# A change to a kernel

A Trainium2 kernel in raw Bass. Each change is traced through the code before it is run; then its result is given, and at the end why.

## The inputs

The reference program's inputs, by name, type and shape:

~~~text
x: float32 [1, 128, 128]
ctx_1024: float32 [1, 2048, 128]
mask_Bx1x1xS2_if1: int32 [1, 1, 1, 2048]
L0_xattn_w_sim: float32 [384]
L0_xattn_b_sim: float32 [1]
L0_xattn_W_qv: float32 [512, 128]
L0_xattn_b_qv: float32 [128]
L0_attn_Wq: float32 [128, 128]
L0_attn_bq: float32 [128]
L0_attn_Wk: float32 [128, 128]
L0_attn_bk: float32 [128]
L0_attn_Wv: float32 [128, 128]
L0_attn_bv: float32 [128]
L0_attn_Wo: float32 [128, 128]
L0_attn_bo: float32 [128]
L0_ffn_q_w: float32 [128, 128]
L0_ffn_q_b: float32 [128]
L0_ffn_k_w: float32 [128, 64]
L0_ffn_k_b: float32 [64]
L0_ffn_v_w: float32 [128, 64]
L0_ffn_v_b: float32 [64]
L0_ffn_o_w: float32 [128, 128]
L0_ffn_o_b: float32 [128]
L0_ffn_router_w: float32 [128, 8]
L0_ffn_router_b: float32 [8]
L0_ffn_w1: float32 [8, 128, 256]
L0_ffn_b1: float32 [8, 256]
L0_ffn_w2: float32 [8, 256, 128]
L0_ffn_b2: float32 [8, 128]
L1_xattn_Wq: float32 [128, 128]
L1_xattn_bq: float32 [128]
L1_xattn_Wk: float32 [128, 128]
L1_xattn_bk: float32 [128]
L1_xattn_Wv: float32 [128, 128]
L1_xattn_bv: float32 [128]
L1_xattn_Wo: float32 [128, 128]
L1_xattn_bo: float32 [128]
L1_attn_qkv_weight: float32 [384, 128]
L1_attn_proj_weight: float32 [128, 128]
L1_attn_proj_bias: float32 [128]
L1_ffn_q_nw: float32 [255, 128]
L1_ffn_q_nb: float32 [255]
L1_ffn_q_w1: float32 [256, 128, 16]
L1_ffn_q_b1: float32 [256, 16]
L1_ffn_q_w2: float32 [256, 16, 128]
L1_ffn_q_b2: float32 [256, 128]
L1_ffn_k_nw: float32 [255, 128]
L1_ffn_k_nb: float32 [255]
L1_ffn_k_w1: float32 [256, 128, 16]
L1_ffn_k_b1: float32 [256, 16]
L1_ffn_k_w2: float32 [256, 16, 128]
L1_ffn_k_b2: float32 [256, 128]
L1_ffn_v_nw: float32 [255, 128]
L1_ffn_v_nb: float32 [255]
L1_ffn_v_w1: float32 [256, 128, 16]
L1_ffn_v_b1: float32 [256, 16]
L1_ffn_v_w2: float32 [256, 16, 128]
L1_ffn_v_b2: float32 [256, 128]
L1_ffn_f_nw: float32 [255, 128]
L1_ffn_f_nb: float32 [255]
L1_ffn_f_w1: float32 [256, 128, 16]
L1_ffn_f_b1: float32 [256, 16]
L1_ffn_f_w2: float32 [256, 16, 128]
L1_ffn_f_b2: float32 [256, 128]
L2_xattn_W_q: float32 [128, 128]
L2_xattn_W_k: float32 [128, 128]
L2_xattn_W_v: float32 [128, 128]
L2_xattn_W_o: float32 [128, 128]
L2_xattn_b_o: float32 [128]
L2_attn_Wqkv: float32 [384, 128]
L2_attn_Wout: float32 [128, 128]
L2_attn_Wpos: float32 [16, 4]
L2_attn_coeffs: float32 [4, 101]
L2_ffn_ln1_scale: float32 [128]
L2_ffn_ln1_bias: float32 [128]
L2_ffn_w_qkv: float32 [128, 384]
L2_ffn_b_qkv: float32 [384]
L2_ffn_w_attnproj: float32 [128, 128]
L2_ffn_b_attnproj: float32 [128]
L2_ffn_ln2_scale: float32 [128]
L2_ffn_ln2_bias: float32 [128]
L2_ffn_w_gate: float32 [128, 8]
L2_ffn_b_gate: float32 [8]
L2_ffn_w_fc: float32 [8, 128, 512]
L2_ffn_b_fc: float32 [8, 512]
L2_ffn_w_fcproj: float32 [8, 512, 128]
L2_ffn_b_fcproj: float32 [8, 128]
L3_xattn_w_kv: float32 [128, 2048]
L3_xattn_w_q: float32 [128, 1024]
L3_xattn_w_out1: float32 [1024, 128]
L3_xattn_w_out2: float32 [128, 128]
L3_xattn_gamma: float32 [128]
L3_attn_Wq: float32 [128, 128]
L3_attn_Wk: float32 [128, 128]
L3_attn_Wv: float32 [128, 128]
L3_attn_Wm1: float32 [32, 128]
L3_attn_bm1: float32 [32]
L3_attn_Wm2: float32 [16, 32]
L3_attn_bm2: float32 [16]
L3_attn_Wproj: float32 [128, 128]
L3_attn_Wfc: float32 [512, 128]
L3_attn_Wcp: float32 [128, 512]
L3_ffn_conf_w: float32 [8, 128]
L3_ffn_conf_b: float32 [8]
L3_ffn_gate_w: float32 [8, 512, 128]
L3_ffn_up_w: float32 [8, 512, 128]
L3_ffn_down_w: float32 [8, 128, 512]
L3_ffn_wealth: float32 [8]
~~~

## The kernel

This version passes the check below. Parts that the changes do not touch are left out, as marked.

~~~python
from contextlib import ExitStack
import numpy as np
import concourse.bass as bass
from concourse import mybir
F32 = mybir.dt.float32
BF16 = mybir.dt.bfloat16
F32R = mybir.dt.float32r
I32 = mybir.dt.int32
ALU = mybir.AluOpType
ACT = mybir.ActivationFunctionType
AX = mybir.AxisListType
P = 128
CTX = 2048
KT_N = CTX // P
BANK = 512
NB = CTX // BANK
H = 16
E = 8
LEAVES = 256
NODES = LEAVES - 1
DEPTH = 8
LW = 16
LEAF1 = LW * P + LW
LEAF = LEAF1 + LW * P + P
WARM = 30
EPS = 1e-5
HIDDEN = -2.0 ** 99
PAIRS = H // 2
PW = 18
VW = PAIRS * PW
QUADS = H // 4
# ... lines 32 to 37 stand in the diff
         ("flip", P), ("hm32", 4), ("hm32m", 4), ("strip", 2 * P - 8),
# ... lines 39 to 43 left out
ROWS = [("b_sim", 1), ("w1", P), ("l0x_b", P), ("l0a_bq", P), ("l0a_bk", P), ("l0a_bv", P), ("l0a_bo", P),
# ... lines 45 to 64 left out
class Steps:
    def __init__(self, sem):
        self.sem, self.order, self.value, self.taken = sem, [], {}, 0
    def plan(self, *names):
        for n in names:
            assert n not in self.value, n
            self.order.append(n)
            self.value[n] = len(self.order)
    def at(self, name):
        return self.value[name]
    def now(self, name):
        assert self.order[self.taken] == name, (self.order[self.taken], name)
        self.taken += 1
        return 1
def build(nc, dram, out, scratch):
    ctx = ExitStack()
    with ctx:
        def sb(name, shape, dt=F32):
            return ctx.enter_context(nc.sbuf_tensor(name, shape, dt))
        def sem(name):
            return ctx.enter_context(nc.semaphore(name))
        ps = ctx.enter_context(nc.psum_tensor("banks", [P, 8, BANK], F32))
        tiles = {n: sb("p_" + n, [P, width(PACKS[n])]) for n in ("first", "const", "cols", "w_a")}
        rows_t = sb("p_rows", [P, width(ROWS)])
        REG = 8192
        region_at = -(-nc.sbuf_base // 32) * 32
# ... lines 91 to 96 stand in the diff
        probsT_at = -(-nc.sbuf_base // 32) * 32
        probsT = sb("probsT", [P, 4, BANK])
# ... lines 99 to 101 left out
        xnT = sb("xnT", [P, P])
# ... lines 103 to 112 left out
        one = sb("one", [P, P])
# ... lines 114 to 124 left out
        seen = sb("seen", [P, 4])
# ... lines 126 to 136 left out
        shared = sb("shared", [P, 16 * P])
# ... lines 138 to 140 left out
        at = {}
        for n, pack in (*((n, PACKS[n]) for n in tiles), ("rows", ROWS)):
            base = rows_t if n == "rows" else tiles[n]
            o = 0
            for name, w in pack:
                at[name if n != "w_a" else "w_" + name] = base[:, o:o + w]
                o += w
        def inside(base, pack):
            o = base
            for name, w in PACKS[pack]:
# ... lines 151 to 157 stand in the diff
        inside(0, "w_l2f")
        inside(inside(w_b_at, "w_b"), "w_c")
        inside(0, "w_l3f")
        inside(2 * REG, "w_l3d")
# ... lines 162 to 165 left out
        keys_r = {"l1x": over("keys_l1x", [P, 4, CTX], region_at + 4 * REG),
# ... lines 167 to 174 left out
        weights_lo = over("weights_lo", [P, KT_N, 2, P], region_at + 4 * 2 * CTX)
        w_vo = region[:, 2 * REG + 3 * CTX:3 * REG]
        b2rows = sbq[:, 8 * P:]
        ident = at["ident"]
        T, V, A, G = (Steps(sem(n)) for n in ("tensor_steps", "vector_steps", "scalar_steps", "gpsimd_steps"))
        PS, PU, PV, PX = (Steps(sem(n)) for n in ("peak_scores", "turned_scores", "weighed_units", "turned_shifts"))
        VM, VL, VQ, VO = (Steps(sem(n)) for n in ("peaks_found", "quad_peaks", "shifts_placed", "quads_taken"))
# ... lines 182 to 190 stand in the diff
        linked = {"v": 0, "a": 0, "g": 0}
# ... lines 192 to 209 left out
        def mm(o, lhsT, rhs, start=True, stop=True):
            return nc.tensor.matmul(o, lhsT, rhs, start=start, stop=stop)
        def tr(o, i, n=P):
            return nc.tensor.transpose(o, i, ident[0:n, 0:n])
        def bc(ap, axis, shape):
# ... lines 215 to 221 stand in the diff
                    load("keys_" + tag, keys_r[tag][32 * part:32 * part + 32, t, :].bitcast(F32), src)
# ... lines 223 to 235 stand in the diff
            load("first", tiles["first"][:, :], dram["first"])
            load("mask", keysT[96:97, :].bitcast(I32), dram["mask"])
            load("cols", tiles["cols"][:, :], dram["cols"])
            load("ctxT", ctxT[:, :], dram["ctxT"])
            load("rows", rows_t[:, :], dram["rows"].partition_broadcast(P))
            load("ctx", values, dram["ctx"])
            load("w_a", tiles["w_a"][:, :], dram["w_a"])
# ... lines 243 to 259 stand in the diff
            sp.wait_ge(V.sem, V.at("l1f.x"))
            hankel = bass.AP(scratch.tensor, 0, [[1, P], [255, H], [1, P]])
            load("bias", biases.rearrange("p (h t) -> p h t", h=H), hankel)
            sp.wait_ge(V.sem, V.at("l2x.o"))
            load("ctx2", values[:, :, 0:P], dram["ctx"])
            load("l2f_b2", b2rows, dram["l2f_b2"].partition_broadcast(P))
            sp.wait_ge(T.sem, T.at(("l3x", "pv", H // 2 - 1, 3)))
            load("w_l3f", region[:, 0:REG], dram["w_l3f"])
            sp.wait_ge(T.sem, T.at(("l3x", "w", H - 1)))
            load("w_l3d", region[:, 2 * REG:2 * REG + width(W_L3D)], dram["w_l3d"])
        def keep(n, bank):
            for _ in range(n):
                mm(ps[:, bank, 0:P], identb[:, :], identb[:, :])
# ... lines 273 to 275 left out
        def norm_vector(dve, tag, src, eps=EPS):
# ... lines 277 to 279 left out
            dve.wait_ge(G.sem, G.at(tag + ".rstd"))
            nc.vector.tensor_scalar(xn[:, :], src, mv[:, 0:1], mv[:, 3:4], ALU.subtract,
                                    ALU.mult).then_inc(V.sem, V.now(tag + ".xn"))
        def norm_gpsimd(pool, tag):
            pool.wait_ge(V.sem, V.at(tag + ".var"))
            nc.gpsimd.tensor_tensor(mv[:, 3:4], mv[:, 2:3], half[:, 0:1], ALU.pow).then_inc(G.sem, G.now(tag + ".rstd"))
# ... lines 286 to 288 left out
        def turn_tensor(pe, tag, src, ready, bank=7, n=P):
            pe.wait_ge(V.sem, V.at(ready))
            tr(ps[0:n, bank, 0:P], src, P).then_inc(T.sem, T.now(tag + ".turned"))
        def turn_vector(dve, tag, dst, bank=7, n=P):
            dve.wait_ge(T.sem, T.at(tag + ".turned"))
            nc.vector.tensor_copy(dst[0:n, :], ps[0:n, bank, 0:P]).then_inc(V.sem, V.now(tag + ".T"))
# ... lines 295 to 337 left out
        def evacuated(eng, tag, g, c):
            steps = A if c < SCALAR_TURNS else V
            eng.wait_ge(steps.sem, steps.at((tag, "e", g, c)))
        def ctx_tensor(pe, tag, nh, score, weigh_tile, last=None):
            def scores(h, *quarters):
                if h == nh:
                    return
                for b in quarters:
                    n = NB * h + b - RING
                    if n >= 0:
                        pe.wait_ge(A.sem, A.at((tag, "x", n // NB, n % NB)))
# ... lines 349 to 380 left out
        def evacuate(eng, tag, g, c):
            eng.wait_ge(T.sem, T.at((tag, "t", g, c)))
            if g:
                eng.wait_ge(T.sem, T.at((tag, "pv", g - 1, c)))
            if c < SCALAR_TURNS:
                nc.scalar.copy(probsT[:, c, :], ps[:, 5 + c % 2, :]).then_inc(A.sem, A.now((tag, "e", g, c)))
# ... lines 387 to 405 left out
        def ctx_scalar(act, tag, nh, scale):
            for g in range(nh):
# ... lines 408 to 410 left out
                for b in QUARTERS:
                    nc.scalar.activation(probs[:, g % 2, b * BANK:(b + 1) * BANK], ring(g, b), ACT.Exp,
                                         bias=nmax[:, g:g + 1], scale=scale,
# ... lines 414 to 416 left out
        def sums_vector(dve, tag, nh, dst):
            dve.wait_ge(A.sem, A.at((tag, "x", nh - 1, NB - 1)))
# ... lines 419 to 427 left out
        def taken(eng, tag, g):
            steps = A if g % 2 else V
            eng.wait_ge(steps.sem, steps.at((tag, "e", g)))
        def heads_tensor(pe, tag, base, q, k, wv):
            for bank, o in ((4, q), (5, k)):
                for t in range(4):
                    m = mm(ps[:, bank, t * P:(t + 1) * P], base[:, o + 8 * t:o + 8 * t + P], xnT[:, :])
                m.then_inc(T.sem, T.now(tag + (".q" if bank == 4 else ".k")))
            mm(ps[:, 6, 0:P], xnT[:, :], wv).then_inc(T.sem, T.now(tag + ".v"))
        def biases_tensor(bank):
            for i in range(4):
                rows = 64 if i < 2 else P
                m = mm(ps[:, bank, 4 * i:4 * i + 4], (pick4 if i < 2 else pick8)[0:rows, :], own_bias[0:rows, i, :])
            m.then_inc(T.sem, T.now("biases"))
        def self_tensor(pe, tag, first=None):
# ... lines 443 to 475 left out
        def self_vector(dve, tag, scale):
            for g in range(4):
# ... lines 478 to 485 left out
                nc.vector.tensor_tensor(probs[:, 1, g * BANK:(g + 1) * BANK].rearrange("p (h t) -> p h t", h=4), s,
                                        bc(nmax[:, 4 * g:4 * g + 4], 2, [P, 4, P]),
                                        ALU.subtract).then_inc(V.sem, V.now((tag, "sub", g)))
# ... lines 489 to 492 left out
            nc.vector.tensor_copy(probs[:, 1, 0:BANK], U).then_inc(V.sem, V.now(tag + ".gathered"))
# ... lines 494 to 511 left out
        def queries_scalar(act, tag, which, scale=1.0):
# ... lines 513 to 518 left out
            for t in range(4):
                m = nc.scalar.activation(qT4[:, t, :], ps[:, 4, t * P:(t + 1) * P], ACT.Identity,
                                         bias=spread_bias[:, which, t:t + 1])
# ... lines 522 to 528 left out
            vl(dve, nc.vector.tensor_tensor(small2[:, :], small2[:, :], at["before"], ALU.mult))
# ... lines 530 to 570 left out
        def moe_scalar(act, tag, func, bias):
            for g in range(tag_groups[tag]):
# ... lines 573 to 578 left out
                else:
                    if g >= 2:
                        act.wait_ge(T.sem, T.at((tag, "o", g - 2)))
                    for j in range(4):
                        m = nc.scalar.activation(probs[:, 1, o + j * P:o + (j + 1) * P], ps[:, g % 2, j * P:(j + 1) * P],
                                                 func, bias=bias[:, 4 * g + j:4 * g + j + 1])
# ... lines 585 to 600 left out
            nc.gpsimd.memset(vaug[:, 0:H * 9], 1.0).then_inc(G.sem, G.now("const"))
# ... lines 602 to 612 left out
            nc.vector.tensor_scalar(keys_r["l1x"][96:97, 0, :], z, seen[96:97, 1:2], HIDDEN, ALU.mult,
                                    ALU.mult).then_inc(V.sem, V.now("mask.row"))
            loaded(dve, "rows")
            nc.vector.tensor_tensor(xb[:, :], xs[:, x_at["l0x"], :], at["l0x_b"], ALU.add)
            vl(dve, nc.vector.tensor_tensor_reduce(tC[:, :], xn[:, :], at["w1"], 1.0, 0.0, ALU.mult, ALU.add,
                                                   small4[:, 0:1]))
# ... lines 619 to 634 left out
        def l0x():
# ... lines 636 to 659 left out
                pe.wait_ge(G.sem, G.at("const"))
# ... lines 661 to 691 left out
                dve.wait_ge(G.sem, G.at("const"))
# ... lines 693 to 726 left out
                act.wait_ge(G.sem, G.at("const"))
# ... lines 728 to 735 left out
            def _(pool):
# ... lines 737 to 759 left out
                nc.gpsimd.memset(values_t[:, 0:KT_N * VW].rearrange("p (u w) -> p u w", w=PW)[:, :, 16:18],
                                 1.0).then_inc(G.sem, G.now("pairs"))
# ... lines 762 to 782 left out
                m.then_inc(G.sem, G.now("wide"))
        def l0a():
# ... lines 785 to 800 left out
            def _(pe):
                for b in (0, 1):
                    keys_tensor(pe, "l1x", at["w_l1x_k"], b, 2 + b)
# ... lines 804 to 809 left out
                mm(ps[:, 5, 300:301], one[96:97, :], seen[96:97, 1:2]).then_inc(T.sem, T.now("mask.any"))
                distance_tensor(pe, 3)
                pe.wait_ge(V.sem, V.at(("l1x", "low", 0)))
                keys_tensor(pe, "l1x", at["w_l1x_k"], 2, 2)
# ... lines 814 to 816 left out
                pe.wait_ge(V.sem, V.at(("l1x", "low", 1)))
                keys_tensor(pe, "l1x", at["w_l1x_k"], 3, 3)
# ... lines 819 to 822 left out
            def rotate(dve, src, bias, dst, name):
# ... lines 824 to 830 left out
                nc.vector.tensor_tensor(dst[:, :], dst[:, :], tF[:, :], ALU.add).then_inc(V.sem, V.now(name))
                dve.wait_ge(V.sem, V.at(name))
            @on("dve")
            def _(dve):
# ... lines 835 to 841 left out
                dve.wait_ge(T.sem, T.at("mask.any"))
                vl(dve, nc.vector.tensor_copy(seen[:, 2:3], ps[:, 5, 300:301]))
                nc.vector.tensor_scalar(seen[:, 0:1], seen[:, 2:3], float(1.0 / np.sqrt(P)), None, ALU.mult)
                nc.vector.tensor_scalar(seen[:, 3:4], seen[:, 2:3], float(-1.0 / np.sqrt(P)), None,
                                        ALU.mult).then_inc(V.sem, V.now("mask"))
# ... lines 847 to 867 left out
        def l0f():
# ... lines 869 to 886 left out
            def _(pe):
                pe.wait_ge(G.sem, G.at("wide"))
                biases_tensor(5)
                pe.wait_ge(G.sem, G.at("prelude"))
# ... lines 891 to 904 left out
            def _(dve):
# ... lines 906 to 912 left out
                nc.vector.tensor_tensor(kT4, ps[:, 5, :].rearrange("p (t n) -> p t n", n=P),
                                        bc(spread_bias[:, 1, :], 2, [P, 4, P]), ALU.add).then_inc(V.sem, V.now("l0f.k"))
# ... lines 915 to 956 left out
        def mix_vector(dve, tag, comb, base, biases=True):
# ... lines 958 to 963 left out
            for e in range(E):
                last = e == E - 1
                dst = xs[:, 1 - x_at[tag], :] if last else (tE, tF)[e % 2][:, :]
# ... lines 967 to 973 left out
        def keys_tensor(pe, tag, wk, b, bank):
            mm(ps[:, bank, :], wk, ctxT[:, b * BANK:(b + 1) * BANK]).then_inc(T.sem, T.now((tag, "kp", b)))
        def keys_scalar(act, tag, bias, b, bank, high):
            act.wait_ge(T.sem, T.at((tag, "kp", b)))
            o = high[:, b * BANK:(b + 1) * BANK].bitcast(F32R)
            if bias is None:
                m = nc.scalar.copy(o, ps[:, bank, :])
            else:
                m = nc.scalar.activation(o, ps[:, bank, :], ACT.Identity, bias=bias)
            m.then_inc(A.sem, A.now((tag, "k", b)))
        def keys_vector(dve, tag, bias, b, bank, high):
            dve.wait_ge(A.sem, A.at((tag, "k", b)))
            c = slice(b * BANK, (b + 1) * BANK)
            if bias is None:
                m = nc.vector.tensor_tensor(keysT[:, c], ps[:, bank, :], high[:, c], ALU.subtract)
            else:
                m = nc.vector.scalar_tensor_tensor(keysT[:, c], ps[:, bank, :], bias, high[:, c], ALU.add, ALU.subtract)
            m.then_inc(V.sem, V.now((tag, "low", b)))
        def values_plan(tag):
            T.plan(*((tag, "vp", b) for b in range(4)))
            A.plan(*((tag, "v", b) for b in range(4)))
        def values_tensor(pe, tag, wv, banks, after):
            for b in range(4):
                if after[b] is not None:
                    pe.wait_ge(V.sem, V.at((tag, "low", after[b])))
                for j in range(4):
# ... lines 1000 to 1011 stand in the diff
            if q >= 2:
                pool.wait_ge(PX.sem, PX.at((tag, q - 2)))
            gl(pool, nc.gpsimd.tensor_copy(shifts[:, s, 1:5].bitcast(F32R), lows[:, s, :]))
# ... lines 1015 to 1028 stand in the diff
                steps.plan(*((tag, q) for q in range(QUADS)))
            for steps in (PU, PV, AP_):
                steps.plan(*((tag, u) for u in range(QUADS * UNITS)))
            T.plan(tag + ".o")
            V.plan(tag + ".o")
# ... lines 1034 to 1044 stand in the diff
                return engine.tensor_tensor(query_r[:, 4 * t * P:4 * (t + 1) * P].rearrange("p (h n) -> p h n", h=4),
                                            bc(hi[:, t * P:(t + 1) * P], 1, [P, 4, P]), bc(heads, 2, [P, 4, P]), ALU.mult)
            @on("pe")
            def _(pe):
                loaded(pe, pack)
                if masked:
                    pe.wait_ge(V.sem, V.at(before))
# ... lines 1052 to 1061 stand in the diff
                        return
                    if h % 4 == 0 and a == 0:
                        queries = G if h else V
# ... lines 1065 to 1078 left out
                def score(u):
# ... lines 1080 to 1084 left out
                    mm(ps[:, 4 + u % 3, :], keys[0:SHOWN, q, t * P:(t + 1) * P],
                       query_r[0:SHOWN, 4 * q * P:4 * (q + 1) * P]).then_inc(PU.sem, PU.now((tag, u)))
                def weigh(u):
# ... lines 1088 to 1091 left out
                    for i in range(2):
                        j = 2 * (t % 2) + i
                        v = t * VW + (2 * q + i) * PW
                        m = mm(ps[32 * j:32 * j + 32, 7, 0:2 * P], values_t[:, v:v + 32],
                               probs[:, u % 8 // 4, u % 4 * BANK + i * 2 * P:u % 4 * BANK + (i + 1) * 2 * P],
                               t < 2, t >= KT_N - 2)
                    m.then_inc(PV.sem, PV.now((tag, u)))
                def fold(q):
                    pe.wait_ge(VO.sem, VO.at((tag, q)))
# ... lines 1101 to 1118 stand in the diff
                peak(9)
# ... lines 1120 to 1137 left out
                keep(18, 6)
                pe.wait_ge(V.sem, V.at(tag + ".o"))
                mm(ps[:, 3, 0:P], tB[:, :], w("o")).then_inc(T.sem, T.now(tag + ".y"))
                keep(4, 6)
# ... lines 1142 to 1162 stand in the diff
                    dve.wait_ge(PS.sem, PS.at((tag, h, a)))
# ... lines 1164 to 1200 left out
                m.then_inc(V.sem, V.now(tag + ".o"))
# ... lines 1202 to 1219 stand in the diff
                        act.wait_ge(PV.sem, PV.at((tag, u - 8)))
                    nc.scalar.activation(probs[:, u % 8 // 4, u % 4 * BANK:(u % 4 + 1) * BANK], ps[:, 4 + u % 3, :], ACT.Exp,
# ... lines 1222 to 1235 stand in the diff
            T.plan("l1a.qkv")
# ... lines 1237 to 1245 left out
            def _(pe):
# ... lines 1247 to 1253 left out
                mm(ps[:, 2, 0:P], xnT[:, :], w[:, 2 * P:3 * P]).then_inc(T.sem, T.now("l1a.qkv"))
# ... lines 1255 to 1257 left out
                mm(ps[:, 4, 0:P], tB[:, :], one[:, :]).then_inc(T.sem, T.now("l1a.kv"))
# ... lines 1259 to 1268 left out
            def _(dve):
                dve.wait_ge(V.sem, V.at("l1x.x"))
# ... lines 1271 to 1288 left out
        def tree_plan(n, func=False):
# ... lines 1290 to 1295 left out
            A.plan(("p", n, 2), ("p", n, 3))
# ... lines 1297 to 1319 stand in the diff
                        m = mm(o, ident, w, c == j == 0, j == 4)
            m.then_inc(T.sem, T.now(("o", n)))
# ... lines 1322 to 1328 stand in the diff
            vl(dve, m)
            m = nc.vector.tensor_tensor(h, h, w1[:, LW * P:LEAF1], ALU.add)
# ... lines 1331 to 1338 left out
            for c in range(2):
                w = second(n, c).rearrange("p (j n) -> p j n", n=P)
                nc.vector.tensor_tensor(w, w, bc(h[:, 4 * c:4 * c + 4], 2, [P, 4, P]), ALU.mult).then_inc(
# ... lines 1342 to 1356 left out
        def walk_vector(dve, first, count, name, place=0):
# ... lines 1358 to 1366 left out
            for d in range(1, DEPTH):
                w = 2 ** d
                dst = paths[:, 0:count, :] if d == DEPTH - 1 else \
# ... lines 1370 to 1381 left out
            nc.vector.tensor_copy(leaf_no[:, first:first + count], leaf_at[:, first:first + count]).then_inc(
# ... lines 1383 to 1385 left out
        def l1f():
# ... lines 1387 to 1389 left out
            G.plan("l1f.sd")
            V.plan("l1f.xx")
            G.plan("l1f.xx")
# ... lines 1393 to 1402 stand in the diff
            T.plan("l1f.s")
# ... lines 1404 to 1407 left out
            T.plan("l1f.av")
# ... lines 1409 to 1415 stand in the diff
            @on("pe")
            def _(pe):
                pe.wait_ge(G.sem, G.at("prelude"))
                keep(24, 1)
                turn_tensor(pe, "l1f.xh", tA[:, :], "l1f.xh")
                pe.wait_ge(V.sem, V.at("l1f.xh.T"))
                loaded(pe, "node")
# ... lines 1423 to 1433 stand in the diff
                pe.wait_ge(V.sem, V.at("l1f.qkv"))
# ... lines 1435 to 1437 left out
                mm(ps[:, 1, 0:P], tG[:, :], tE[:, :]).then_inc(T.sem, T.now("l1f.av"))
# ... lines 1439 to 1444 stand in the diff
                dve.wait_ge(V.sem, V.at("l1a.x"))
# ... lines 1446 to 1451 left out
                dve.wait_ge(G.sem, G.at("l1f.sd"))
                nc.vector.tensor_scalar(mv[:, 2:3], mv[:, 3:4], 1e-5, None, ALU.add).then_inc(V.sem, V.now("l1f.xx"))
                dve.wait_ge(G.sem, G.at("l1f.xx"))
                nc.vector.tensor_scalar(tA[:, :], xn[:, :], mv[:, 0:1], mv[:, 3:4], ALU.subtract,
                                        ALU.mult).then_inc(V.sem, V.now("l1f.xh"))
                turn_vector(dve, "l1f.xh", xnT)
                loaded(dve, "node")
                dve.wait_ge(T.sem, T.at("l1f.nodes"))
# ... lines 1460 to 1467 stand in the diff
                nc.vector.tensor_copy(tC[:, :], ps[:, 4, 0:P])
# ... lines 1469 to 1480 left out
                turn_vector(dve, "l1f.y", xnT, 7)
# ... lines 1482 to 1484 left out
                tree_vector(dve, "f", tB[:, :], True)
# ... lines 1486 to 1499 stand in the diff
                norm_gpsimd(pool, "l1f")
                pool.wait_ge(V.sem, V.at("l1f.sd"))
# ... lines 1502 to 1507 stand in the diff
                tree_gather(pool, "k")
                tree_gather(pool, "v")
# ... lines 1510 to 1515 stand in the diff
            T.plan("l2a.q", "l2a.k", "l2a.v")
            V.plan("l2a.k", "l2a.v")
            A.plan("l2a.q")
            G.plan("l3x.split")
# ... lines 1520 to 1523 left out
            def _(pe):
                loaded(pe, "bias")
                def bias(g):
# ... lines 1527 to 1537 left out
                mm(ps[:, 7, 0:P], tB[:, :], at["w_b.l2a_o"]).then_inc(T.sem, T.now("l2a.y"))
            @on("dve")
            def _(dve):
                dve.wait_ge(V.sem, V.at("l2x.x"))
# ... lines 1542 to 1555 left out
            def _(pool):
                norm_gpsimd(pool, tag)
                gl(pool, nc.gpsimd.tensor_copy(ctx_hi[:, :], ctxT[:, :]))
                nc.gpsimd.tensor_tensor(ctx_lo[:, :], ctxT[:, :], ctx_hi[:, :].bitcast(F32),
                                        ALU.subtract).then_inc(G.sem, G.now("l3x.split"))
        def l2f():
# ... lines 1562 to 1589 left out
            def _(pe):
                pe.wait_ge(G.sem, G.at("prelude"))
# ... lines 1592 to 1609 left out
                mm(ps[:, 7, 0:P], tB[:, :], at["w_b.l2f_p"]).then_inc(T.sem, T.now("l2f.ap"))
# ... lines 1611 to 1615 left out
                mm(ps[:, 7, 0:E], xnT[:, :], at["w_b.l2f_g"]).then_inc(T.sem, T.now("l2f.route"))
                loaded(pe, "w_l2f")
                def rank(pe):
                    pe.wait_ge(V.sem, V.at("l2f.mask"))
# ... lines 1620 to 1626 left out
            def affine(dve, ready, name, dst, scale, bias):
                dve.wait_ge(V.sem, V.at(ready))
                vl(dve, nc.vector.tensor_tensor(dst[:, :], xn[:, :], scale, ALU.mult))
                nc.vector.tensor_tensor(dst[:, :], dst[:, :], bias, ALU.add).then_inc(V.sem, V.now(name))
            @on("dve")
            def _(dve):
# ... lines 1633 to 1641 left out
                nc.vector.tensor_tensor(kT4, ps[:, 5, :].rearrange("p (t n) -> p t n", n=P),
                                        bc(spread_bias[:, 3, :], 2, [P, 4, P]), ALU.add).then_inc(V.sem, V.now("l2f.k"))
# ... lines 1644 to 1658 left out
                nc.vector.tensor_tensor(s[:, 32:40], s[:, 16:24], s[:, 24:32], ALU.mult).then_inc(V.sem, V.now("l2f.mask"))
# ... lines 1660 to 1683 left out
            def _(pool):
# ... lines 1685 to 1689 left out
                nc.gpsimd.tensor_tensor(rows_lo[:, :], values_t[:, 0:CTX], rows_hi[:, :].bitcast(F32),
                                        ALU.subtract).then_inc(G.sem, G.now("l3x.rows"))
        def l3x():
# ... lines 1693 to 1756 left out
            def high(act, n):
# ... lines 1758 to 1760 left out
                m.then_inc(A.sem, A.now(("l3x.qhi", n)))
            def rest(dve, n):
                dve.wait_ge(A.sem, A.at(("l3x.qhi", n)))
# ... lines 1764 to 1768 left out
            def _(pe):
# ... lines 1770 to 1783 left out
                def score(h, b):
                    hi, lo = query_r[:, h * P:(h + 1) * P], query_lo[:, h * P:(h + 1) * P]
# ... lines 1786 to 1803 left out
                def weigh(p, cs):
# ... lines 1805 to 1809 left out
                    for c in cs:
                        pe.wait_ge(V.sem, V.at((tag, "e", 2 * p + 1, c)))
                        for t in range(4 * c, 4 * c + 4):
                            hi, lo = (of[:, t, :, :].rearrange("p a b -> p (a b)") for of in (weights_hi, weights_lo))
# ... lines 1814 to 1850 left out
            def _(dve):
# ... lines 1852 to 1865 left out
                def low(g, c):
# ... lines 1867 to 1917 left out
            def _(act):
                high(act, 0)
                def weight(g):
# ... lines 1921 to 1923 left out
                    for half in range(2):
                        o = half * 2 * BANK
                        nc.scalar.activation(probs[:, g % 2, o:o + 2 * BANK],
                                             ps[:, 2 * half:2 * half + 2, :].rearrange("p a b -> p (a b)"), ACT.Exp,
                                             bias=nmax[:, g:g + 1], scale=0.125,
# ... lines 1929 to 2138 left out
        wide_high = probsT[:, :, :].rearrange("p a b -> p (a b)")
        tmp18 = sb("halves", [P, 36])
        paths = sbq[:, 0:3 * LEAVES].rearrange("p (n k) -> p n k", n=3)
# ... lines 2142 to 2191 left out
def constants():
# ... lines 2193 to 2207 left out
    c["before"] = np.tile((e[None, :] < e[:, None]).reshape(1, E * E), (P, 1))
# ... lines 2209 to 2218 left out
    step = np.clip(np.round(far * f(63)), 0, 63)
# ... lines 2220 to 2226 left out
def packed(inputs):
# ... lines 2228 to 2247 left out
    ctx = a["ctx_1024"].reshape(CTX, P)
# ... lines 2249 to 2256 left out
    rows = [a["L0_xattn_b_sim"], ws[0:P], a["L0_xattn_b_qv"], a["L0_attn_bq"], a["L0_attn_bk"], a["L0_attn_bv"],
# ... lines 2258 to 2291 left out
def kernel(**inputs):
# ... lines 2293 to 2296 left out
    dram = {}
    for n, v in arrays.items():
        dram[n] = nc.dram_tensor("in_" + n, v.shape, mybir.dt.from_np(v.dtype), kind="ExternalInput").ap()
# ... lines 2300 to 2304 left out
~~~

## The check

Each version is built for the chip and then run in the instruction-level simulator with its race detector on. The run must end, and the outputs must be finite and agree with the reference within bounds. A version can fail by a data race, a semaphore race, a deadlock, NaN or inf, wrong values, a read of memory that it has not written, or a refusal by the build. The simulator fills memory that was never written with NaN and refuses most reads of bytes that still belong to an earlier tile. The race detector takes semaphore waits and drains, with what follows from them, as order. Queue order serves between TensorE's matmuls and transposes, except in the row-tile case below; on another engine it does not order a compute instruction's write after an earlier compute instruction's read, whatever the distance. It also counts as data races, when nothing orders them, two engines on one PSUM bank and 32-partition quadrant, reads included; two matmuls from different row tiles of one tiling mode into one bank and quadrant; and two Pool instructions in which different Q7 cores both read or both write the same 16 partitions, the cores being counted from each operand's start partition. A wait on an engine's compute instruction covers its earlier compute instructions. Most reads of SBUF or PSUM bytes last written under another tensor's name are refused, padding included.

## Change 1, to the kernel above

~~~diff
--- before.py
+++ after.py
@@ -32,6 +32,8 @@
 UNITS = KT_N
 SHOWN = 105
 LEAD = 11
+VALUE_BANKS = (6, 7, 4, 7)
+KEY_BANKS = (4, 5, 6, 5)
 FIRST = [("ident", P)]
 CONST = [("causal", P), ("cos", P), ("sin", P), ("tri", P), ("iota1", P), ("hm8", H),
          ("hm4", H), ("bm8", P), ("bm4", P), ("before", E * E), ("gather", 15 * 16),
@@ -91,6 +93,7 @@
         region = sb("region", [P, 3 * REG])
         ctxT = sb("ctxT", [P, CTX])
         keysT = sb("keysT", [P, CTX])
+        w_k2 = sb("w_k2", [P, P])
         values_at = -(-nc.sbuf_base // 32) * 32
         values_t = sb("values", [P, KT_N * VW + 16])
         probs = sb("probs", [P, 2, CTX])
@@ -151,7 +154,9 @@
                 at[pack + "." + name] = region[:, o:o + w]
                 o += w
             return o
-        leaves = {n: region[:, o:o + LEAF] for n, o in (("q", 0), ("v", LEAF), ("k", 2 * REG), ("f", 0))}
+        spare = probs[:, :, :].rearrange("p a b -> p (a b)")
+        leaves = {n: (region[:, o:o + LEAF1], region[:, o + LEAF1:o + LEAF]) for n, o in (("q", 0), ("v", LEAF), ("f", 0))}
+        leaves["k"] = (spare[:, 0:LEAF1], values_t[:, 0:LEAF - LEAF1])
         w_b_at = 2 * REG - width(W_B) - width(W_C)
         assert w_b_at >= max(2 * LEAF, REG)
         inside(2 * REG, "w_l0f")
@@ -182,9 +187,9 @@
         GX, AP_ = (Steps(sem(n)) for n in ("shifts_split", "units_weighted"))
         v_link, a_link, g_link = sem("vector_link"), sem("scalar_link"), sem("gpsimd_link")
         loads = {n: sem("loaded_" + n) for n in
-                 ("x", "first", "const", "cols", "rows", "w_a", "ctxT", "ctx", "mask", "w_l0f", "l0f_b2", "node",
+                 ("x", "first", "w_k2", "const", "cols", "rows", "w_a", "ctxT", "ctx", "mask", "w_l0f", "l0f_b2", "node",
                   *("leaf1_" + t for t in "qkvf"),
-                  *("leaf2_" + t for t in "qkvf"), "w_b", "w_c", "w_l2f", "l2f_b2", "w_l3f", "w_l3d", "ctx2", "bias", "keys_l1x", "keys_l2x")}
+                  *("leaf2_" + t for t in "qkvf"), "w_b", "w_c", "w_l2f", "l2f_b2", "w_l3f", "w_l3d", "ctx2", "bias", "keys_l1x", "keys_l2x", "rows_l2x")}
         load_n = {}
         stored = sem("stored")
         bias_out = sem("bias_stored")
@@ -215,7 +220,8 @@
             return ap.unsqueeze(axis).broadcast_to(shape)
         x_at = {n: i % 2 for i, n in enumerate(STAGES)}
         def stack_keys(sp, tag, high):
-            sp.wait_ge(V.sem, V.at((tag, "low", 3)))
+            low = G if tag == "l2x" else V
+            sp.wait_ge(low.sem, low.at((tag, "low", 3)))
             for t in range(4):
                 for part in range(3):
                     src = (high if part < 2 else keysT[:, :])[32 * t:32 * t + 32, :]
@@ -223,13 +229,12 @@
                 if tag == "l1x" and t:
                     load("keys_" + tag, keys_r[tag][96:97, t, :].bitcast(F32), keys_r[tag][96:97, 0, :].bitcast(F32))
             if tag == "l2x":
-                load("keys_" + tag, keys_r[tag][96:SHOWN, :, :].rearrange("p t (a b) -> p (t a) b", b=P).bitcast(F32),
-                     bc(one[96:SHOWN, :], 1, [SHOWN - 96, 4 * KT_N, P]))
+                load("rows_l2x", keys_r["l2x"][96:SHOWN, :, :].bitcast(F32), keys_r["l1x"][96:SHOWN, :, :].bitcast(F32))
         def load(name, dst, src):
             load_n[name] = load_n.get(name, 0) + 16
             nc.sync.dma_start(dst, src).then_inc(loads[name], 16)
         def loaded(eng, name):
-            eng.wait_ge(loads[name], {"node": 32, "keys_l1x": 15 * 16, "keys_l2x": 13 * 16}.get(name, 16))
+            eng.wait_ge(loads[name], {"node": 32, "keys_l1x": 15 * 16, "keys_l2x": 12 * 16}.get(name, 16))
         @on("sp")
         def _(sp):
             load("x", xs[:, 0, :], dram["x"])
@@ -243,17 +248,17 @@
             load("const", tiles["const"][:, :], dram["const"])
             load("w_l0f", region[:, 2 * REG:2 * REG + width(W_L0F)], dram["w_l0f"])
             load("l0f_b2", b2rows, dram["l0f_b2"].partition_broadcast(P))
+            load("w_k2", w_k2[:, :], dram["w_b"][:, 4 * P:5 * P])
             sp.wait_ge(V.sem, V.at("d.3"))
             nc.sync.dma_start(scratch, dists[:, :]).then_inc(bias_out, 16)
             stack_keys(sp, "l1x", shared[:, :])
-            loaded(sp, "keys_l1x")
+            stack_keys(sp, "l2x", wide_high)
+            loaded(sp, "rows_l2x")
+            sp.wait_ge(V.sem, V.at("l1x.o"))
             load("node", nodew, dram["node"])
             load("node", nbias, dram["nbias"].partition_broadcast(P))
-            sp.wait_ge(V.sem, V.at("l1x.o"))
             load("w_b", region[:, w_b_at:w_b_at + width(W_B)], dram["w_b"])
             load("w_c", region[:, w_b_at + width(W_B):2 * REG], dram["w_c"])
-            sp.wait_ge(T.sem, T.at(("o", "k")))
-            stack_keys(sp, "l2x", wide_high)
             sp.wait_ge(T.sem, T.at(("o", "f")))
             load("w_l2f", region[:, 0:REG], dram["w_l2f"])
             sp.wait_ge(bias_out, 16)
@@ -1000,12 +1005,24 @@
                     t = 4 * b + j
                     m = mm(ps[:, banks[b], j * P:(j + 1) * P], ctxT[:, t * P:(t + 1) * P], wv)
                 m.then_inc(T.sem, T.now((tag, "vp", b)))
+        def value_scalar(act, tag, b, bank):
+            act.wait_ge(T.sem, T.at((tag, "vp", b)))
+            o = values_t[:, 4 * b * VW:4 * (b + 1) * VW].rearrange("p (u w) -> p u w", w=PW)
+            nc.scalar.copy(o[:, :, 0:16], ps[:, bank, :].rearrange("p (u w) -> p u w", w=16)).then_inc(
+                A.sem, A.now((tag, "v", b)))
         def values_scalar(act, tag, banks):
             for b in range(4):
-                act.wait_ge(T.sem, T.at((tag, "vp", b)))
-                o = values_t[:, 4 * b * VW:4 * (b + 1) * VW].rearrange("p (u w) -> p u w", w=PW)
-                nc.scalar.copy(o[:, :, 0:16], ps[:, banks[b], :].rearrange("p (u w) -> p u w", w=16)).then_inc(
-                    A.sem, A.now((tag, "v", b)))
+                value_scalar(act, tag, b, banks[b])
+        def key_scalar(act, b):
+            act.wait_ge(T.sem, T.at(("l2x", "kp", b)))
+            c = slice(b * BANK, (b + 1) * BANK)
+            nc.scalar.copy(wide_high[:, c].bitcast(F32R), ps[:, KEY_BANKS[b], :])
+            nc.scalar.copy(keysT[:, c], ps[:, KEY_BANKS[b], :]).then_inc(A.sem, A.now(("l2x", "k", b)))
+        def low_gpsimd(pool, b):
+            pool.wait_ge(A.sem, A.at(("l2x", "k", b)))
+            c = slice(b * BANK, (b + 1) * BANK)
+            nc.gpsimd.tensor_tensor(keysT[:, c], keysT[:, c], wide_high[:, c], ALU.subtract).then_inc(
+                G.sem, G.now(("l2x", "low", b)))
         def shift_gpsimd(pool, tag, q):
             s = q % 2
             pool.wait_ge(VL.sem, VL.at((tag, q)))
@@ -1015,14 +1032,21 @@
             nc.gpsimd.tensor_tensor(shifts[:, s, 5:9], lows[:, s, :], shifts[:, s, 1:5],
                                     ALU.subtract).then_inc(GX.sem, GX.now((tag, q)))
         def cross(tag, before, w, scale, masked, q_bias, v_bias, o_bias, pack):
-            V.plan(tag + ".ones")
+            G.plan(tag + ".row4")
             start_plan(tag)
-            T.plan(tag + ".q")
-            A.plan(tag + ".qhi")
+            T.plan((tag, "product", 0), (tag, "product", 1))
+            A.plan((tag, "high", 0), (tag, "high", 1))
             if masked:
-                values_plan(tag)
-            V.plan(tag + ".qs", (tag, "q", 0))
-            G.plan(*((tag, "q", t) for t in range(1, 4)))
+                T.plan(("l2x", "kp", 0), (tag, "vp", 0), (tag, "vp", 1), ("l2x", "kp", 1), ("l2x", "kp", 2), (tag, "vp", 2),
+                       ("l2x", "kp", 3), (tag, "vp", 3))
+                A.plan(("l2x", "k", 0), (tag, "v", 0), (tag, "v", 1), ("l2x", "k", 1), ("l2x", "k", 2), (tag, "v", 2),
+                       ("l2x", "k", 3), (tag, "v", 3))
+            V.plan((tag, "lowq", 0), (tag, "q", 0), (tag, "lowq", 1))
+            if masked:
+                G.plan((tag, "q", 1), ("l2x", "low", 0), (tag, "q", 2), ("l2x", "low", 1), (tag, "q", 3), ("l2x", "low", 2),
+                       ("l2x", "low", 3))
+            else:
+                G.plan(*((tag, "q", t) for t in range(1, 4)))
             PS.plan(*((tag, h, a) for h in range(H) for a in range(2)))
             VM.plan(*((tag, h, a) for h in range(H) for a in range(2)))
             for steps in (VL, GX, PX, VQ, VO):
@@ -1034,11 +1058,15 @@
             T.plan(tag + ".y")
             V.plan(tag + ".x")
             keys = keys_r[tag]
-            hi = keysT[:, 3 * BANK:]
+            home = shared if masked else keysT
+            hi = home[:, 3 * BANK:]
+            groups = ((0,), (1, 2, 3))
             heads = at["hm32m"]
             last = QUADS * UNITS
             def taken_quad(q):
-                return keysT[:, q * P:(q + 1) * P]
+                return home[:, q * P:(q + 1) * P]
+            def product(t, rows):
+                return ps[rows, 5 if t else 4, t * P:(t + 1) * P]
             def turned(q):
                 return ps[96:128, 1 if q else 6, 0:P]
             def spread(engine, t):
@@ -1052,10 +1080,13 @@
                 keep(18, 0)
                 start_tensor(pe, tag)
                 pe.wait_ge(V.sem, V.at(tag + ".xn.T"))
-                for t in range(4):
-                    m = mm(ps[:, 4, t * P:(t + 1) * P], w("q")[:, t * P:(t + 1) * P], xnT[:, :])
-                m.then_inc(T.sem, T.now(tag + ".q"))
+                for i, group in enumerate(groups):
+                    for t in group:
+                        m = mm(product(t, slice(0, P)), w("q")[:, t * P:(t + 1) * P], xnT[:, :])
+                    m.then_inc(T.sem, T.now((tag, "product", i)))
                 loaded(pe, "keys_" + tag)
+                if not masked:
+                    loaded(pe, "rows_l2x")
                 def peak(k):
                     h, a = k // 2, k % 2
                     if h >= H:
@@ -1101,18 +1132,34 @@
                     mm(ps[:, 0, 0:P], quad_rows[:, 112 - 32 * q:240 - 32 * q], taken_quad(q), q == 0, q == QUADS - 1)
                     return mm(ps[:, 1, 0:P], quad_sums[:, 112 - 32 * q:240 - 32 * q], taken_quad(q), q == 0,
                               q == QUADS - 1)
-                def value(t):
-                    bank = (5, 6, 7, 5)[t // 4]
-                    if t == 12:
+                def value(b):
+                    if b == 2:
+                        pe.wait_ge(A.sem, A.at(("l2x", "k", 0)))
+                    if b == 3:
+                        pe.wait_ge(A.sem, A.at((tag, "v", 1)))
+                    for j in range(4):
+                        t = 4 * b + j
+                        m = mm(ps[:, VALUE_BANKS[b], j * P:(j + 1) * P], ctxT[:, t * P:(t + 1) * P], w("v"))
+                    m.then_inc(T.sem, T.now((tag, "vp", b)))
+                def key(b):
+                    if b == 0:
+                        loaded(pe, "w_k2")
+                    if b == 1:
+                        pe.wait_ge(V.sem, V.at((tag, "lowq", 1)))
+                    if b == 2:
                         pe.wait_ge(A.sem, A.at((tag, "v", 0)))
-                    m = mm(ps[:, bank, t % 4 * P:(t % 4 + 1) * P], ctxT[:, t * P:(t + 1) * P], w("v"))
-                    if t % 4 == 3:
-                        m.then_inc(T.sem, T.now((tag, "vp", t // 4)))
+                    if b == 3:
+                        pe.wait_ge(A.sem, A.at(("l2x", "k", 1)))
+                    keys_tensor(pe, "l2x", w_k2[:, :], b, KEY_BANKS[b])
+                early = {0: (key, 0), 1: (value, 0), 2: (value, 1), 3: (key, 1), 4: (key, 2), 5: (value, 2), 6: (key, 3),
+                         7: (value, 3)}
                 for k in range(9):
                     peak(k)
-                    if masked and k:
-                        value(2 * k - 2)
-                        value(2 * k - 1)
+                    if masked and k < 8:
+                        step, b = early[k]
+                        step(b)
+                    elif not masked and k:
+                        keep(6, 7)
                 if masked:
                     pe.wait_ge(A.sem, A.at((tag, "v", 3)))
                 turn(0)
@@ -1142,21 +1189,21 @@
             @on("dve")
             def _(dve):
                 dve.wait_ge(V.sem, V.at(before))
-                loaded(dve, "keys_" + tag)
-                nc.vector.memset(hi[96:128, :], 1.0 if masked else 0.0).then_inc(V.sem, V.now(tag + ".ones"))
                 start_vector(dve, tag, o_bias)
-                dve.wait_ge(A.sem, A.at(tag + ".qhi"))
-                low = hi[32:64, :]
-                if masked:
-                    for t in range(4):
-                        c = slice(t * P, (t + 1) * P)
-                        m = nc.vector.scalar_tensor_tensor(low[:, c], ps[32:64, 4, c], q_bias[32:64, t:t + 1], low[:, c],
-                                                           ALU.add, ALU.subtract)
-                else:
-                    m = nc.vector.tensor_tensor(low, ps[32:64, 4, :], low, ALU.subtract)
-                m.then_inc(V.sem, V.now(tag + ".qs"))
-                dve.wait_ge(V.sem, V.at(tag + ".qs"))
-                spread(nc.vector, 0).then_inc(V.sem, V.now((tag, "q", 0)))
+                for i, group in enumerate(groups):
+                    dve.wait_ge(A.sem, A.at((tag, "high", i)))
+                    for t in group if masked else group[:1]:
+                        low = hi[32:64, t * P:(t + 1 if masked else group[-1] + 1) * P]
+                        o = ps[32:64, 5 if t else 4, t * P:(t + 1 if masked else group[-1] + 1) * P]
+                        if masked:
+                            m = nc.vector.scalar_tensor_tensor(low, o, q_bias[32:64, t:t + 1], low, ALU.add, ALU.subtract)
+                        else:
+                            m = nc.vector.tensor_tensor(low, o, low, ALU.subtract)
+                    m.then_inc(V.sem, V.now((tag, "lowq", i)))
+                    if i == 0:
+                        dve.wait_ge(V.sem, V.at((tag, "lowq", 0)))
+                        dve.wait_ge(G.sem, G.at(tag + ".row4"))
+                        spread(nc.vector, 0).then_inc(V.sem, V.now((tag, "q", 0)))
                 def peak(h, a):
                     if h >= H:
                         return
@@ -1202,18 +1249,25 @@
                 end_vector(dve, tag, ps[:, 3, 0:P], xb[:, :], tag + ".y")
             @on("act")
             def _(act):
-                act.wait_ge(T.sem, T.at(tag + ".q"))
                 loaded(act, "keys_" + tag)
+                for i, group in enumerate(groups):
+                    act.wait_ge(T.sem, T.at((tag, "product", i)))
+                    for t in group if masked else group[:1]:
+                        o = hi[0:96, t * P:(t + 1 if masked else group[-1] + 1) * P].bitcast(F32R)
+                        if masked:
+                            m = nc.scalar.activation(o, product(t, slice(0, 96)), ACT.Identity, bias=q_bias[0:96, t:t + 1])
+                        else:
+                            m = nc.scalar.copy(o, ps[0:96, 5 if t else 4, t * P:(group[-1] + 1) * P])
+                    m.then_inc(A.sem, A.now((tag, "high", i)))
                 if masked:
-                    for t in range(4):
-                        c = slice(t * P, (t + 1) * P)
-                        m = nc.scalar.activation(hi[0:96, c].bitcast(F32R), ps[0:96, 4, c], ACT.Identity,
-                                                 bias=q_bias[0:96, t:t + 1])
-                else:
-                    m = nc.scalar.copy(hi[0:96, :].bitcast(F32R), ps[0:96, 4, :])
-                m.then_inc(A.sem, A.now(tag + ".qhi"))
-                if masked:
-                    values_scalar(act, tag, (5, 6, 7, 5))
+                    key_scalar(act, 0)
+                    value_scalar(act, tag, 0, VALUE_BANKS[0])
+                    value_scalar(act, tag, 1, VALUE_BANKS[1])
+                    key_scalar(act, 1)
+                    key_scalar(act, 2)
+                    value_scalar(act, tag, 2, VALUE_BANKS[2])
+                    key_scalar(act, 3)
+                    value_scalar(act, tag, 3, VALUE_BANKS[3])
                 for u in range(last):
                     act.wait_ge(PU.sem, PU.at((tag, u)))
                     if u >= 8:
@@ -1222,14 +1276,23 @@
                                          scale=seen[:, 0:1] if masked else scale).then_inc(AP_.sem, AP_.now((tag, u)))
             @on("pool")
             def _(pool):
+                loaded(pool, "keys_" + tag)
+                pool.wait_ge(G.sem, G.at(tag + ".row4") - 1)
+                nc.gpsimd.memset(hi[96:128, :], 1.0 if masked else 0.0).then_inc(G.sem, G.now(tag + ".row4"))
+                pool.wait_ge(G.sem, G.at(tag + ".row4"))
                 norm_gpsimd(pool, tag)
                 if not masked:
                     nc.gpsimd.memset(shifts[:, :, 0:1].rearrange("p s c -> p (s c)"), 0.0)
-                pool.wait_ge(V.sem, V.at(tag + ".qs"))
+                pool.wait_ge(V.sem, V.at((tag, "lowq", 1)))
                 for t in range(1, 4):
                     spread(nc.gpsimd, t).then_inc(G.sem, G.now((tag, "q", t)))
+                    if masked and t < 3:
+                        low_gpsimd(pool, t - 1)
                 for q in range(QUADS):
                     shift_gpsimd(pool, tag, q)
+                    if masked and q == 0:
+                        low_gpsimd(pool, 2)
+                        low_gpsimd(pool, 3)
         def l1a():
             tag = "l1a"
             start_plan(tag)
@@ -1297,23 +1360,23 @@
             T.plan(("o", n))
         def tree_gather(pool, n):
             i = TREES.index(n)
-            for layer, dst in ((1, leaves[n][:, 0:LEAF1]), (2, leaves[n][:, LEAF1:LEAF])):
+            for layer, dst in zip((1, 2), leaves[n]):
                 nc.gpsimd.indirect_dma_start(dst, None, dram[f"tree{layer}_{n}"], bass.IndirectOffsetOnAxis(
                     leaf_no[:, i:i + 1], 0)).then_inc(loads[f"leaf{layer}_{n}"], 16)
         def units(n):
             i = TREES.index(n)
             return small3[:, LW * i:LW * (i + 1)]
         def second(n, c):
-            return leaves[n][:, LEAF1 + 4 * c * P:LEAF1 + 4 * (c + 1) * P]
+            return leaves[n][1][:, 4 * c * P:4 * (c + 1) * P]
         def tree_tensor(pe, n, turned):
             o = ps[:, 4 + TREES.index(n), 0:P]
             loaded(pe, "leaf1_" + n)
-            keep(44 if n == "f" else WARM, 0)
+            keep({"q": WARM, "f": 44}.get(n, 0), 0)
             for c in range(4):
                 made = A if c >= 2 else V
                 pe.wait_ge(made.sem, made.at(("p", n, c)))
                 for j in range(5 if c == 3 else 4):
-                    w = second(n, c)[:, j * P:(j + 1) * P] if j < 4 else leaves[n][:, LEAF - P:LEAF]
+                    w = second(n, c)[:, j * P:(j + 1) * P] if j < 4 else leaves[n][1][:, LW * P:]
                     if turned:
                         m = mm(o, w, ident, c == j == 0, j == 4)
                     else:
@@ -1322,7 +1385,7 @@
         def tree_vector(dve, n, x, func=False):
             loaded(dve, "leaf1_" + n)
             h = units(n)
-            w1 = leaves[n]
+            w1 = leaves[n][0]
             for j in range(LW):
                 w = w1[:, j * P:(j + 1) * P]
                 m = nc.vector.tensor_tensor_reduce(w, x, w, 1.0, 0.0, ALU.mult, ALU.add, h[:, j:j + 1])
@@ -1393,10 +1456,7 @@
             V.plan("l1f.xh")
             turn_plan("l1f.xh")
             T.plan("l1f.nodes")
-            T.plan(*(("l2x", "kp", b) for b in range(NB)))
-            A.plan(*(("l2x", "k", b) for b in range(NB)))
-            values_plan("l2x")
-            V.plan("l1f.pathq", "l1f.paths", *(("l2x", "low", b) for b in range(NB)))
+            V.plan("l1f.pathq", "l1f.paths")
             for n in "qkv":
                 tree_plan(n)
             V.plan("l1f.qkv")
@@ -1409,7 +1469,9 @@
             V.plan("l1f.y")
             turn_plan("l1f.y")
             T.plan("l1f.nodef")
+            values_plan("l2x")
             V.plan("l1f.pathf")
+            G.plan("l2x.ones")
             tree_plan("f", True)
             V.plan("l1f.x")
             s = small4
@@ -1423,11 +1485,6 @@
                 for j in range(3):
                     m = mm(logits(j), xnT[:, :], nodew[:, j * NODES:(j + 1) * NODES])
                 m.then_inc(T.sem, T.now("l1f.nodes"))
-                loaded(pe, "w_b")
-                for b in range(NB):
-                    keys_tensor(pe, "l2x", at["w_b.l2x_k"], b, 3 + b)
-                values_tensor(pe, "l2x", at["w_b.l2x_v"], (7, 3, 4, 5), (None, 0, 1, 2))
-                pe.wait_ge(A.sem, A.at(("l2x", "v", 3)))
                 tree_tensor(pe, "q", True)
                 tree_tensor(pe, "k", True)
                 tree_tensor(pe, "v", False)
@@ -1439,6 +1496,8 @@
                 turn_tensor(pe, "l1f.y", tB[:, :], "l1f.y", 7)
                 pe.wait_ge(V.sem, V.at("l1f.y.T"))
                 mm(logits(0), xnT[:, :], nodew[:, 3 * NODES:4 * NODES]).then_inc(T.sem, T.now("l1f.nodef"))
+                loaded(pe, "w_b")
+                values_tensor(pe, "l2x", at["w_b.l2x_v"], (2, 3, 4, 5), (None,) * 4)
                 tree_tensor(pe, "f", False)
             @on("dve")
             def _(dve):
@@ -1460,8 +1519,6 @@
                 walk_vector(dve, 0, 1, "l1f.pathq")
                 dve.wait_ge(V.sem, V.at("l1f.pathq"))
                 walk_vector(dve, 1, 2, "l1f.paths", 1)
-                for b in range(NB):
-                    keys_vector(dve, "l2x", None, b, 3 + b, wide_high)
                 for n in "qkv":
                     tree_vector(dve, n, tA[:, :])
                 dve.wait_ge(T.sem, T.at(("o", "v")))
@@ -1486,14 +1543,12 @@
                 end_vector(dve, tag, ps[:, 7, 0:P], xb[:, :], ("o", "f"))
             @on("act")
             def _(act):
-                for b in range(NB):
-                    keys_scalar(act, "l2x", None, b, 3 + b, wide_high)
-                values_scalar(act, "l2x", (7, 3, 4, 5))
                 for n in "qkv":
                     tree_scalar(act, n)
                 act.wait_ge(V.sem, V.at("l1f.m"))
                 nc.scalar.activation(tF[:, :], ps[:, 0, 0:P], ACT.Exp, bias=s[:, 1:2], scale=float(1.0 / np.sqrt(P)),
                                      accum_out=s[:, 2:3]).then_inc(A.sem, A.now("l1f.p"))
+                values_scalar(act, "l2x", (2, 3, 4, 5))
                 tree_scalar(act, "f", ACT.Gelu)
             @on("pool")
             def _(pool):
@@ -1502,6 +1557,7 @@
                 nc.gpsimd.tensor_tensor(mv[:, 3:4], mv[:, 2:3], half[:, 1:2], ALU.pow).then_inc(G.sem, G.now("l1f.sd"))
                 pool.wait_ge(V.sem, V.at("l1f.xx"))
                 nc.gpsimd.tensor_tensor(mv[:, 3:4], mv[:, 2:3], half[:, 0:1], ALU.pow).then_inc(G.sem, G.now("l1f.xx"))
+                loaded(pool, "rows_l2x")
                 pool.wait_ge(V.sem, V.at("l1f.pathq"))
                 tree_gather(pool, "q")
                 pool.wait_ge(V.sem, V.at("l1f.paths"))
@@ -1510,6 +1566,9 @@
                 pool.wait_ge(V.sem, V.at("l1f.pathf"))
                 pool.wait_ge(T.sem, T.at(("o", "q")))
                 tree_gather(pool, "f")
+                pool.wait_ge(T.sem, T.at(("o", "k")))
+                nc.gpsimd.memset(values_t[:, 0:KT_N * VW].rearrange("p (u w) -> p u w", w=PW)[:, :, 16:18],
+                                 1.0).then_inc(G.sem, G.now("l2x.ones"))
         def l2a():
             tag = "l2a"
             start_plan(tag)
~~~

### Trace

1. Hunks in order.
- Constants `VALUE_BANKS`, `KEY_BANKS`.
- SBUF tile `w_k2` [P,P].
- `leaves` become pairs, and leaf "k" moves from region 2*REG to `probs` and `values_t`.
- New load semaphores `w_k2` and `rows_l2x`.
- `stack_keys` for l2x waits on G, and its rows 96:105 are copied from keys_l1x. The count drops from 13 to 12.
- The sp queue stacks l2x keys during l1x, and the node load moves behind `l1x.o`.
- `value_scalar`, `key_scalar`, `low_gpsimd` are added.
- `cross`: new plans, `home`, products split over banks 4 and 5, key and value work between peaks, row memset moved to Pool.
- Tree helpers take pairs.
- l1f: key work removed, values moved after `l1f.nodef` into banks 2 to 5, ones memset `l2x.ones` added.

2. Leaf sizes. LEAF1 = 16*128+16 = 2064 and LEAF = 2064+2048+128 = 4240, so layer 2 is 2176 wide. `spare` holds 4096 and `values_t` holds 16*144+16 = 2320. `leaves[n][1][:, LW * P:]` is columns 2048:2176, one 128 block. `second(n, 1)` ends at 1024 in its own pair. All fit.

3. Key semaphore counts. The l2x loop makes 4*3 = 12 DMAs, hence 12*16, and the extra `if tag == "l1x" and t` adds 3 for l1x only, 15. `rows_l2x` is one DMA, default 16. `w_k2` likewise.

4. Do plan and issue order agree on T in l1x? Issue: product 0, product 1, then k=0 key 0, k=1 value 0, k=2 value 1, k=3 key 1, k=4 key 2, k=5 value 2, k=6 key 3, k=7 value 3. The plan lists kp0, vp0, vp1, kp1, kp2, vp2, kp3, vp3. ACT: high 0, high 1, k0, v0, v1, k1, k2, v2, k3, v3, as planned. Pool: row4, rstd from `norm_gpsimd`, q1, low0, q2, low1, q3, then after shift 0 low2, low3. The printed plan has the same order. V: lowq 0, q 0, lowq 1. No assertion in `Steps.now` is provoked by the printed lines.

5. PSUM banks in l1x. Key 0 writes bank 4, which held product 0. ACT and V read it there; peak 0 comes first and its `queries = G if h else V` gate rests on V q 0, after lowq 0, after A high 0. The wait line itself is left out, but the names are printed. Value 0 takes bank 6 and value 1 bank 7; the turned xn in 7 was read before `xn.T`, which PE waited for. Key 1 on bank 5 waits `V.at((tag, "lowq", 1))`. Key 2 on 6 waits A v0, value 2 on 4 waits A k0, key 3 on 5 waits A k1, value 3 on 7 waits A v1. Each is the last reader of its bank. Before turn and scoring, `pe.wait_ge(A.sem, A.at((tag, "v", 3)))` is ACT's last key/value step, so banks 4 to 7 are free.

6. ACT against V on one bank: V's lowq i waits high i, the same group. High 1 uses bank 5 while lowq 0 reads bank 4. PE's product 1 writes bank 5 while ACT reads 4. No shared bank and quadrant.

7. Deadlock? Pool's low 0 needs A k0, which needs kp0, which needs peak 0, which needs V q0 and G row4. Row4 is earlier on Pool. Low 1 needs kp1 after peak 3, which needs V only. Peak 8 (h=4) needs G q1, before low 0. Shift 0 needs the quad peak of h 0 to 3, peaks 0 to 7, none of which needs Pool beyond row4 and rstd. Low 2 and low 3 need kp2 and kp3 by k=6. Shift 1 follows. On sp, `stack_keys(sp, "l2x", ...)` blocks until low 3; the loads behind it (node, w_b) are first wanted in l1f. No cycle.

8. `shared` as `home` in l1x: stack DMAs read it for keys_l1x. ACT and Pool both do `loaded(..., "keys_l1x")` before writing hi; V's write into hi[32:64] waits A high. Removing V's own load wait is therefore covered transitively. The node load, which formerly stood right after the shared-reading stack, now waits `V.at("l1x.o")`, after the folds whose results feed it. If nodew lies over `shared`, that move is what protects it.

9. `keysT` in l1x: `key_scalar` writes it after ACT's `loaded(keys_l1x)`, so the stack's reads are over. ACT writes high, then the full value, and the semaphore sits on the second; a wait on it covers the first. Pool subtracts in place, SBUF operands only. In l2x, hi in `keysT` is overwritten after `loaded keys_l2x` on ACT and Pool, and Pool's own earlier work is waited by `G.at(tag + ".row4") - 1`.

10. `wide_high` is a view of probsT, now written during l1x. ctx stages use probsT in l0x; printed l1x code uses probs, query_r, home and values_t. Whether query_r or another live tensor lies at `probsT_at` is in lines left out, so nothing is concluded.

11. keys_l2x lands at 2*REG if the old wait on ("o","k") and old leaf k are read together. The earlier occupant there is w_l0f, finished in l0f; the G low 3 chain passes through T kp in l1x. Leaf k has left that place, so nothing in l1f overwrites the stacked keys.

12. Rows copied from keys_l1x: row 96 is the mask row times HIDDEN, finite. Its DMAs are complete since low 3 follows ACT's `loaded keys_l1x`. In l2x, query row 96 is hi memset 0.0 times heads, and `shifts[:, :, 0:1]` is 0, so the product is 0. Rows 97:105 meet l1x's own shift columns, so they must be ones there already. All four t are read by l1x at 0:SHOWN, so written. Leaf v spans 4240:8480 and reaches into keys_l1x at 8192, but Pool waits `rows_l2x` first. sp also waits it before w_b.

13. `values_t` in l1f: leaf k's layer 2 is consumed by T o k. ACT's values copy waits T vp, later on PE, so o k is covered; Pool's ones memset waits `("o", "k")` explicitly. ACT fills columns 0:16 of each 18, Pool 16:18, disjoint. The ones reach l2x's weigh through G q waits, later on Pool. Padding 2304:2318 is untouched by the leaf.

14. Removed `pe.wait_ge(A.sem, A.at(("l2x", "v", 3)))`: tree f's c=2 waits A ("p","f",2), planned after the values, so PE still knows banks 2 to 5 are read. Before values, PE waited `l1f.y.T`, after V's reads of tree banks 4 to 6; the nodef logits go to `logits(0)`, and the old use of banks 3 to 7 beside live logits places them in 0 to 2.

15. `probs` for leaf k: Pool gathers after V paths, long after l1x's weighs; l2x's exp waits PU, after tree k's matmuls. In l2x `keep(6, 7)` precedes weigh, whose t<2 starts clear each quadrant.

16. `w_k2` reads w_b columns 4P:5P. W_B's order is left out; a 4P-wide q followed by k fits `w("q")[:, t * P:...]`. Its 512 bytes per partition cannot be summed against an unseen total.

17. Weighing: no printed line yields a fault. The riskiest new access is the early write of `keysT` and `wide_high` in l1x, closed for keysT by ACT's `loaded(act, "keys_" + tag)`; the unseen placement around probsT and the W_B offset remain as risk. The forecast is a pass.

Verdict before the run: it passes the check (chance of passing: 75 in 100).

### Result

The version passed the check. It also gave the right result on a Trainium2 chip.

## Why change 1 passed

A near version failed with a data race:

~~~text
RaceCondition: Serialization hazard (Pool instruction with Q7 core 0 writing SBUF partitions 96-111 then Pool instruction with Q7 core 6 writing SBUF partitions 96-111): the earlier instruction is Pool instruction #49 and engine Pool is only synchronized with Pool instructions through #48 when the current instruction issues; two Q7 cores both reading, or both writing, the same 16 SBUF partitions at the same time can corrupt data and hang the Pool engine (seen on trn2 hardware). Make the Pool engine wait for the earlier instruction's completion before it issues the current one.
Earlier instruction:
[cut]
~~~

From that version to this one:

~~~diff
--- before.py
+++ after.py
@@ -1280,8 +1280,8 @@
                 pool.wait_ge(G.sem, G.at(tag + ".row4") - 1)
                 nc.gpsimd.memset(hi[96:128, :], 1.0 if masked else 0.0).then_inc(G.sem, G.now(tag + ".row4"))
+                pool.wait_ge(G.sem, G.at(tag + ".row4"))
                 norm_gpsimd(pool, tag)
                 if not masked:
                     nc.gpsimd.memset(shifts[:, :, 0:1].rearrange("p s c -> p (s c)"), 0.0)
-                pool.wait_ge(G.sem, G.at(tag + ".row4"))
                 pool.wait_ge(V.sem, V.at((tag, "lowq", 1)))
                 for t in range(1, 4):
~~~

The easiest place to break is the row memset, which this change moves from Vector to Pool: `nc.gpsimd.memset(hi[96:128, :], ...)`. Its operand starts at partition 96, so Q7 core 0 writes partitions 96-111. `norm_gpsimd` follows and writes `mv[:, 3:4]` from partition 0, so core 6 writes 96-111. The deciding rule, from the message and the stated check, is that two Pool instructions in which different cores write the same 16 partitions need a completion wait between them. The Trainium skill's GPSIMD engine reference supports this: consecutive Pool instructions are no barrier between cores.

The near version put `pool.wait_ge(G.sem, G.at(tag + ".row4"))` after `norm_gpsimd` and the `shifts` memset. The wait on `G.at(tag + ".row4") - 1` covers only Pool work before the row memset. That fits the message, where #49 is the earlier instruction and Pool is synchronized only through #48. The later instruction is likely the `ALU.pow` in `norm_gpsimd`; the cut message does not name it. Its wait on `tag + ".var"` gives no help, because Vector waits for `row4` only just before `spread(nc.vector, 0)`, after `start_vector`.

This version waits for `row4` directly after the memset, so every later Pool instruction in the stage starts after it is complete. The earlier `- 1` wait does the same on the other side.

The trace in hindsight. The forecast rested on steps 4, 5, 7 and 9, whose order, bank and wait checks recount correctly: key 2 on bank 6 waits `(tag, "v", 0)`, and value 3 on bank 7 waits `(tag, "v", 1)`.

The trace did not reach the nearest risk. Step 4 lists row4 and then rstd on Pool, and step 9 cites the `- 1` wait, but no step counts cores from start partition 96 or names the full `row4` wait before `norm_gpsimd`.

Steps 10, 14 and 16 lean on left-out lines (`probsT` placement, logits banks, the `W_B` order), and step 12 infers ones in rows 97:105. The pass settles these for this kernel.

To carry over. When a change moves a write onto Pool with an operand that starts above partition 0, count the Q7 cores from that start and check for a completion wait between it and each neighbouring Pool instruction that writes the same 16 partitions.
